# A change to a kernel

A Trainium2 kernel in raw Bass. Each change is traced through the code before it is run; then its result is given, and at the end why.

## The inputs

The reference program's inputs, by name, type and shape:

~~~text
L0_attn_inputs: float32 [16, 256, 128]
L0_attn_nu_log: float32 [128]
L0_attn_theta_log: float32 [128]
L0_attn_B_re: float32 [128, 128]
L0_attn_B_im: float32 [128, 128]
L0_attn_C_re: float32 [128, 128]
L0_attn_C_im: float32 [128, 128]
L0_attn_D_skip: float32 [128]
L0_ffn_gate_w: float32 [64, 128]
L0_ffn_gate_bias: float32 [64]
L0_ffn_Wg: float32 [64, 88, 128]
L0_ffn_Wu: float32 [64, 88, 128]
L0_ffn_Wd: float32 [64, 128, 88]
L0_ffn_Sg: float32 [176, 128]
L0_ffn_Su: float32 [176, 128]
L0_ffn_Sd: float32 [128, 176]
~~~

## The kernel

This version passes the check below. Parts that the changes do not touch are left out, as marked.

~~~python
from contextlib import ExitStack
import concourse.bass as bass
from concourse import mybir
F32 = mybir.dt.float32
F32R = mybir.dt.float32r
ALU = mybir.AluOpType
ACT = mybir.ActivationFunctionType
AX = mybir.AxisListType
P = 128
PI = 3.14159265358979
TWO_PI_A = 6.28125
TWO_PI_B = 2 * PI - TWO_PI_A
ROUND = 12582912.0
GONE = -3.0e38
LN_EPS = 1e-05
LRU_EPS = 1e-05
WEIGHT_EPS = 1e-20
ROUTED_SCALE = 2.5
TOP_GROUPS = 4
DVE_STEPS = ["stats", "mean_var", "xn", "choice", "pair_max", "quad_max", "quad_second", "group_max", "group_second",
             "group_score", "beats", "ties", "order", "rank", "group_mask", "masked", "masked_zero", "top8", "struck",
             "chosen", "chosen_sum", "sum_eps", "sum_inv", "weight", "weight_T"]
DRIVE_STEPS = ["in_im_sin", "in_im_cos", "in_re_cos", "in_re_sin", "scan_re", "scan_im"]
ACT_STEPS = ["x_T", "scores"]
NORM_STEPS = ["var_eps", "rstd"]
POOL_STEPS = ["skip", "turned_re", "turned_im", "re_cos", "im_sin", "h_re", "re_sin", "im_cos", "h_im"]
PE_STEPS = ["x_turn", "logits", "weight_turn"]
DRIVES = ["drive_im", "drive_re"]
POOL_SETUP = ["consts", "masks", "rates", "exponents", "powers", "one_e2", "one_e2_eps", "gamma"]
DVE_SETUP = ["gate_T", "angle", "turns", "whole_turns", "less_a", "less_b", "clamped", "size", "tables", "shared_lo", "lru_lo"]
ACT_SETUP = ["sin_cos", "shared_hi", "lru_hi"]
PE_SETUP = ["gate_turn", "shared_turn", "down_turn", "lru_turn"]
def after(eng, semaphore, steps, name, n=0):
    eng.wait_ge(semaphore, n * len(steps) + steps.index(name) + 1)
def build(nc, x, nu_log, theta_log, B_re, B_im, C_re, C_im, D_skip, gate_w, gate_bias,
          Wg, Wu, Wd, Sg, Su, Sd, out):
    BATCH, SEQ, D = x.shape
    E, I, _ = Wg.shape
    NG = 8
    PG = E // NG
    T = 512
    SUB = T // P
    NT = BATCH * SEQ // T
    NSEQ = T // SEQ
    R = P // E
    J = I // R
    SC = 2
    SH = Sg.shape[0] // SC
    U = J + SC
    LAG = 3
    HEAD = 5
    BUF = 2
    RING = 4
    LRU_AT = (36, 42)
    V = U + len(LRU_AT)
# ... lines 56 to 59 left out
    with ctx:
        def sb(name, shape, dt=F32):
            return ctx.enter_context(nc.sbuf_tensor(name, shape, dt))
        def pb(name):
            return ctx.enter_context(nc.psum_tensor(name, [P, 512], F32))
        def sem(name):
            return ctx.enter_context(nc.semaphore(name))
        with nc.sbuf_tensor("raw_wg", [P, J, D], F32) as raw_wg, nc.sbuf_tensor("raw_wu", [P, J, D], F32) as raw_wu, \
                nc.sbuf_tensor("raw_wd", [P, D, J], F32) as raw_wd:
# ... lines 69 to 86 left out
        before = sb("before", [P, NG, NG])
# ... lines 88 to 96 left out
        x_res = sb("x_res", [P, SUB, D])
        x_T = sb("x_T", [P, T])
        x_hi = sb("x_hi", [P, T], F32R)
        x_lo = sb("x_lo", [P, T], F32R)
        weight_T = sb("weight_T", [P, T])
        skip = sb("skip", [P, T])
        lru = sb("lru", [P, 4, T])
        small = sb("small", [P, 64])
        route = sb("route", [P, 7 * SUB * E])
        stats = small[:, 0:24].rearrange("p (s k) -> p s k", k=6)
        mv = small[:, 24:32].rearrange("p (s k) -> p s k", k=2)
        var_eps, rstd, w_sum, w_sum_eps, w_inv = (small[:, 32 + SUB * k:32 + SUB * (k + 1)] for k in range(5))
        h_parts = (lru[:, 0, :], lru[:, 2, :])
        y_T = lru[:, 0, :]
        (NU_LOG, THETA_LOG, DSKIP, NU, THETA, NEG_NU, DECAY, NEG_2NU, E2, ONE_E2, ONE_E2_EPS, GAMMA, BASE_E,
         HALF, HALF_PI) = range(15)
        def col(k):
            return cols[:, k:k + 1]
        def part(k):
            return route[:, k * SUB * E:(k + 1) * SUB * E]
        NSG = SUB * NG
        scores, choice = part(0), part(1)
        hi4, lo4 = (part(2)[:, k * NSG * 4:(k + 1) * NSG * 4].rearrange("p (g k) -> p g k", k=4) for k in range(2))
        hi2, mid2, low2, second2 = (part(3)[:, k * NSG * 2:(k + 1) * NSG * 2].rearrange("p (g k) -> p g k", k=2)
                                    for k in range(4))
        best, mid1, low1, second, score, rank, group_mask = (part(4)[:, k * NSG:(k + 1) * NSG] for k in range(7))
        top8 = part(4)[:, 7 * NSG:8 * NSG].rearrange("p (s k) -> p s k", k=8)
        beats, ties = (part(k).rearrange("p (g h) -> p g h", h=NG) for k in (5, 6))
        masked, masked_zero, struck, chosen = part(5), part(6), part(5), part(6)
        weight = route[:, 2 * SUB * E:4 * SUB * E].rearrange("p (s e r) -> p s e r", s=SUB, r=R)
        p_g = [pb(f"p_g{i}") for i in range(2)]
        p_u = [pb(f"p_u{i}") for i in range(2)]
        p_y = pb("p_y")
        p_a = pb("p_a")
        p_b = pb("p_b")
        p_c = pb("p_c")
        raw_lru = skip[:, :]
        x_res_flat = x_res[:, :, :].rearrange("p s d -> p (s d)")
        raw_gate = x_res_flat[0:E, 0:D]
        raw_sd = x_res_flat[:, D:D + SC * SH]
        raw_sg, raw_su = (lru[0:SH, k, SEQ:SEQ + SC * D].rearrange("p (c d) -> p c d", c=SC) for k in range(2))
        GROUP = 4
        groups = [(m, a) for a in range(0, J, GROUP) for m in range(2)]
        EARLY = 2
        turn_banks = [p_b, p_c]
        ROWS = 16
        pieces = range(0, D, ROWS)
        rates_in, gate_in, bias_in, lru_in, shared_in = (
            sem(s) for s in ("rates_in", "gate_in", "bias_in", "lru_in", "shared_in"))
        w_in = [sem(f"w_in{i}") for i in range(len(groups))]
        wd_in = [sem(f"wd_in{k}") for k in range(len(pieces))]
        x_loaded = sem("x_loaded")
        res_loaded = sem("res_loaded")
        stored = sem("stored")
        pool_setup, dve_setup, act_setup, pe_setup = (sem(f"{e}_setup") for e in ("pool", "dve", "act", "pe"))
        pool_step, dve_step, act_step, pe_step = (sem(f"{e}_step") for e in ("pool", "dve", "act", "pe"))
        pool_norm, pe_drive, dve_drive, x_hi_ready, x_lo_ready = (
            sem(s) for s in ("pool_norm", "pe_drive", "dve_drive", "x_hi_ready", "x_lo_ready"))
        w_turned, w_hi, w_lo = sem("w_turned"), sem("w_hi"), sem("w_lo")
        wd_hi, wd_lo = sem("wd_hi"), sem("wd_lo")
        g_ready, u_ready, silu_ready, up_ready, hid_ready, hi_ready, lo_ready, y_done = (
            sem(s) for s in ("g_ready", "u_ready", "silu_ready", "up_ready", "hid_ready", "hi_ready", "lo_ready",
                             "y_done"))
        y_moved, y_turned, out_ready = sem("y_moved"), sem("y_turned"), sem("out_ready")
        last_lo = sem("last_lo")
        def rows(j):
            return P if j >= SC else SH
        def half(n, h):
            return slice(h * n // 2, (h + 1) * n // 2)
        def place(j):
            return j + sum(j >= at for at in LRU_AT)
        lru_place = [at + r for r, at in enumerate(LRU_AT)]
        lru_behind = {at - 1: r for r, at in enumerate(LRU_AT)}
        def ring_free(eng, semaphore, n, q):
            if not first(n) or q >= RING:
                eng.wait_ge(semaphore, V * n + q - RING + 1)
        def first(n, tile=0):
            return isinstance(n, int) and n == tile
        def group_part(i, h):
            m, a = groups[i]
            return (wg, wu)[m][h][:, a * P:(a + GROUP) * P]
        def down_part(k, h):
            return wd[h][:, :].rearrange("p (j d) -> p d j", d=D)[:, pieces[k]:pieces[k] + ROWS, :]
        def raw_down(k):
            return raw_wd[:, pieces[k]:pieces[k] + ROWS, :]
        def turn_bank(i):
            return (p_g[1], p_u[1])[i] if i < EARLY else turn_banks[i % 2]
        turn_after = {j: i for j, i in enumerate(range(EARLY, 16))}
        turn_after.update({24 + 2 * k: i for k, i in enumerate(range(16, len(groups)))})
        block = ctx.enter_context(nc.Block())
        @block.sync
        def _(sp):
            sp.dma_start(x_in[:, :, :], x_tiles[0]).then_inc(x_loaded, 16)
            for k, v in ((NU_LOG, nu_log), (THETA_LOG, theta_log)):
                sp.dma_start(col(k), v.rearrange("(p o) -> p o", o=1)).then_inc(rates_in, 16)
            sp.dma_start(raw_gate, gate_w).then_inc(gate_in, 16)
            wide = [w.rearrange("e (r j) d -> (e r) j d", r=R) for w in (Wg, Wu)]
            def load_group(i):
                m, a = groups[i]
                sp.dma_start(raw_w[m][:, a:a + GROUP, :], wide[m][:, a:a + GROUP, :]).then_inc(w_in[i], 16)
            def load_down(k):
                d = pieces[k]
                for r in range(R):
                    sp.dma_start(raw_wd[r::R, d:d + ROWS, :],
                                 Wd[:, d:d + ROWS, r * J:(r + 1) * J]).then_inc(wd_in[k], 16)
            load_down(0)
            sp.dma_start(bias[:, :], gate_bias.partition_broadcast(P)).then_inc(bias_in, 16)
            load_group(0)
            load_group(1)
            load_down(1)
            for k, m in enumerate((B_re, B_im, C_re, C_im)):
                sp.dma_start(raw_lru[:, k * P:(k + 1) * P], m).then_inc(lru_in, 16)
            sp.dma_start(col(DSKIP), D_skip.rearrange("(p o) -> p o", o=1)).then_inc(lru_in, 16)
            load_down(2)
            sp.dma_start(raw_sg, Sg.rearrange("(c p) d -> p c d", c=SC)).then_inc(shared_in, 16)
            sp.dma_start(raw_su, Su.rearrange("(c p) d -> p c d", c=SC)).then_inc(shared_in, 16)
            sp.dma_start(raw_sd, Sd).then_inc(shared_in, 16)
            for k in range(3, len(pieces)):
                load_down(k)
            for i in range(EARLY, len(groups)):
                load_group(i)
            after(sp, pe_setup, PE_SETUP, "down_turn")
            sp.dma_start(x_res[:, :, :], x_tiles[0]).then_inc(res_loaded, 16)
            def store(n):
                sp.wait_ge(out_ready, n + 1)
                sp.dma_start(out_tiles[n], x_res[:, :, :]).then_inc(stored, 16)
            def load_x(n):
                after(sp, pe_step, PE_STEPS, "x_turn", n - 1)
                sp.dma_start(x_in[:, :, :], x_tiles[n]).then_inc(x_loaded, 16)
            def store_and_load_res(n):
                store(n)
                sp.wait_ge(stored, 16 * n + 16)
                sp.dma_start(x_res[:, :, :], x_tiles[n + 1]).then_inc(res_loaded, 16)
            load_x(1)
            with sp.Fori(0, NT - 2) as t:
                load_x(t + 2)
                store_and_load_res(t)
            store_and_load_res(NT - 2)
            for h in range(2):
                sp.wait_ge(out_ready, NT + h)
                sp.dma_start(out_tiles[NT - 1][:, half(SUB, h), :], x_res[:, half(SUB, h), :]).then_inc(stored, 16)
            sp.wait_ge(stored, 16 * (NT + 1))
        @block.gpsimd
        def _(pool):
            pool.memset(ident[:, :], 0.0)
            pool.memset(before[:, :, :], 1.0)
            pool.memset(minus_half[:, :], -0.5)
            pool.memset(eps[:, :], LN_EPS)
            pool.memset(col(BASE_E), 2.718281828459045)
            pool.memset(col(HALF), 0.5)
            pool.memset(col(HALF_PI), PI / 2)
            pool.iota(decay[:, :], [[1, SEQ]], base=0, channel_multiplier=0,
                      allow_small_or_imprecise_dtypes=True).then_inc(pool_setup, 1)
            after(pool, pool_setup, POOL_SETUP, "consts")
            pool.affine_select(out=ident[:, :], in_=ident[:, :], compare_op=ALU.not_equal, fill=1.0,
                               base=0, pattern=[[-1, P]], channel_multiplier=1)
            pool.affine_select(out=before[:, :, :], in_=before[:, :, :], compare_op=ALU.is_gt, fill=0.0,
                               base=0, pattern=[[1, NG], [-1, NG]], channel_multiplier=0).then_inc(pool_setup, 1)
            pool.wait_ge(rates_in, 32)
            pool.tensor_tensor(col(NU), col(BASE_E), col(NU_LOG), ALU.pow)
            pool.tensor_tensor(col(THETA), col(BASE_E), col(THETA_LOG), ALU.pow).then_inc(pool_setup, 1)
            def norm_scale(n):
                after(pool, dve_step, DVE_STEPS, "mean_var", n)
                pool.tensor_tensor(var_eps, mv[:, :, 1], eps[:, :], ALU.add).then_inc(pool_norm, 1)
                after(pool, pool_norm, NORM_STEPS, "var_eps", n)
                pool.tensor_tensor(rstd, var_eps, minus_half[:, :], ALU.pow).then_inc(pool_norm, 1)
# ... lines 263 to 275 left out
            def down_lo(k):
                pool.wait_ge(wd_hi, k + 1)
                pool.tensor_tensor(down_part(k, 1), raw_down(k),
                                   down_part(k, 0).bitcast(F32), ALU.subtract).then_inc(wd_lo, 1)
            def turned_re(n):
                after(pool, dve_drive, DRIVE_STEPS, "in_re_cos", n)
                pool.tensor_tensor(lru[:, 0, :], lru[:, 0, :], lru[:, 1, :], ALU.add).then_inc(pool_step, 1)
            def turned_im(n):
                after(pool, dve_drive, DRIVE_STEPS, "in_re_sin", n)
                pool.tensor_tensor(lru[:, 2, :], lru[:, 2, :], lru[:, 3, :], ALU.subtract).then_inc(pool_step, 1)
            def time(table):
                return table[:, :].unsqueeze(1).to_broadcast([P, NSEQ, SEQ])
            def by_time(a):
                return a.rearrange("p (s t) -> p s t", t=SEQ)
            def re_cos(n):
                after(pool, dve_drive, DRIVE_STEPS, "scan_re", n)
                pool.tensor_tensor(by_time(lru[:, 0, :]), by_time(lru[:, 1, :]), time(cos_t), ALU.mult).then_inc(pool_step, 1)
            def im_sin(n):
                after(pool, dve_drive, DRIVE_STEPS, "scan_im", n)
                pool.tensor_tensor(by_time(lru[:, 2, :]), by_time(lru[:, 3, :]), time(sin_t), ALU.mult).then_inc(pool_step, 1)
            def real_state(n):
                after(pool, pool_step, POOL_STEPS, "im_sin", n)
                pool.tensor_tensor(h_parts[0], lru[:, 0, :], lru[:, 2, :], ALU.subtract).then_inc(pool_step, 1)
            def re_sin(n):
                after(pool, pool_step, POOL_STEPS, "h_re", n)
                pool.tensor_tensor(by_time(lru[:, 2, :]), by_time(lru[:, 1, :]), time(sin_t), ALU.mult).then_inc(pool_step, 1)
            def im_cos(n):
                after(pool, pool_step, POOL_STEPS, "re_sin", n)
                pool.tensor_tensor(by_time(lru[:, 1, :]), by_time(lru[:, 3, :]), time(cos_t), ALU.mult).then_inc(pool_step, 1)
            def imaginary_state(n):
                after(pool, pool_step, POOL_STEPS, "im_cos", n)
                pool.tensor_tensor(h_parts[1], lru[:, 2, :], lru[:, 1, :], ALU.add).then_inc(pool_step, 1)
            def skipped(n):
                after(pool, act_step, ACT_STEPS, "x_T", n)
                if first(n):
                    after(pool, pe_setup, PE_SETUP, "lru_turn")
                    pool.wait_ge(lru_in, 16 * 5)
                else:
                    pool.wait_ge(y_moved, n)
                pool.tensor_tensor(skip[:, :], x_T[:, :], col(DSKIP).to_broadcast([P, T]), ALU.mult).then_inc(pool_step, 1)
            def lo(n, j):
                q, m = place(j), rows(j)
                if first(n, NT - 1) and j == U - 1:
                    return
                pool.wait_ge(hi_ready, V * n + q + 1)
                pool.tensor_tensor(hid_lo[0:m, q % RING, :], hid[0:m, q % RING, :],
# ... lines 322 to 330 left out
            def head(n):
                for j in range(HEAD):
                    lo(n, j)
                    if j == 2:
                        skipped(n)
            def rest(n, more):
                for j in range(HEAD, U):
                    lo(n, j)
                    if more and j == 8:
                        norm_scale(n + 1)
                    if j in recurrence:
                        recurrence[j](n)
            for k in range(len(pieces)):
                down_lo(k)
            pool.wait_ge(wd_lo, len(pieces))
            head(0)
            rest(0, True)
# ... lines 348 to 353 left out
        def _(act):
            act.preload_act_table(ACT.Sin)
            def sin_and_cos():
                after(act, dve_setup, DVE_SETUP, "size")
                act.activation(sin_t[:, :], lru[:, 2, 0:SEQ], ACT.Sin)
                act.activation(cos_t[:, :], lru[:, 3, 0:SEQ], ACT.Sin, scale=-1.0,
                               bias=col(HALF_PI)).then_inc(act_setup, 1)
            def lru_high():
                after(act, pe_setup, PE_SETUP, "lru_turn")
                act.copy(lru_w[0][:, 0:3 * P], p_a[:, 0:3 * P])
                act.activation(lru_w[0][:, 3 * P:4 * P], p_a[:, 3 * P:4 * P], ACT.Copy,
                               scale=-1.0).then_inc(act_setup, 1)
            def shared_high():
                after(act, pe_setup, PE_SETUP, "shared_turn")
                act.copy(sg[0][:, :], p_c[:, 0:SC * SH])
                act.copy(su[0][:, :], p_c[:, SC * SH:2 * SC * SH])
                after(act, pe_setup, PE_SETUP, "down_turn")
                act.copy(sd[0][:, :], p_y[0:SH, 0:SC * D]).then_inc(act_setup, 1)
            def x_transposed(n):
                after(act, pe_step, PE_STEPS, "x_turn", n)
                if not first(n):
                    after(act, pool_step, POOL_STEPS, "skip", n - 1)
                    act.wait_ge(x_lo_ready, n)
                act.copy(x_T[:, :], p_a[:, :]).then_inc(act_step, 1)
            def sigmoid(n):
                after(act, pe_step, PE_STEPS, "logits", n)
                if not first(n):
                    after(act, dve_step, DVE_STEPS, "chosen", n - 1)
                act.activation(scores, p_b[:, 0:SUB * E], ACT.Sigmoid).then_inc(act_step, 1)
            def x_high(n):
                after(act, act_step, ACT_STEPS, "x_T", n)
                if not first(n):
                    act.wait_ge(u_ready, U * n)
                act.copy(x_hi[:, :], x_T[:, :]).then_inc(x_hi_ready, 1)
            def silu(n, j):
                k, m = U * n + j, rows(j)
                act.wait_ge(g_ready, k + 1)
                act.activation(p_g[j % 2][0:m, :], p_g[j % 2][0:m, :], ACT.Silu).then_inc(silu_ready, 1)
            def hi(n, j):
                q, m = place(j), rows(j)
                act.wait_ge(hid_ready, U * n + j + 1)
                ring_free(act, y_done, n, q)
                act.copy(hid_hi[0:m, q % RING, :], hid[0:m, q % RING, :]).then_inc(hi_ready, 1)
                if j in lru_behind:
                    r = lru_behind[j]
                    q = lru_place[r]
                    after(act, pool_step, POOL_STEPS, ("h_re", "h_im")[r], n)
                    ring_free(act, y_done, n, q)
                    act.copy(hid_hi[:, q % RING, :], h_parts[r]).then_inc(hi_ready, 1)
            def group_hi(i):
                act.wait_ge(w_turned, i + 1)
                act.copy(group_part(i, 0), turn_bank(i)[:, :]).then_inc(w_hi, 1)
            def down_hi(k):
                act.wait_ge(wd_in[k], 16 * R)
                act.copy(down_part(k, 0), raw_down(k)).then_inc(wd_hi, 1)
            prepare = {14: x_transposed, 16: sigmoid}
            down_hi(0)
            x_transposed(0)
            x_high(0)
            sin_and_cos()
            sigmoid(0)
            down_hi(1)
            shared_high()
            group_hi(0)
            group_hi(1)
            down_hi(2)
            lru_high()
            act.preload_act_table(ACT.Silu)
            down_hi(3)
            silu(0, 0)
            down_hi(4)
            silu(0, 1)
            for k in range(5, len(pieces)):
                down_hi(k)
            for j in range(HEAD):
                if j >= 2:
                    silu(0, j)
                if j == 1:
                    act.wait_ge(wd_lo, (BUF + RING + 2) * T // (ROWS * J) + 1)
                if j == 3:
                    act.wait_ge(wd_lo, len(pieces))
                if j:
                    hi(0, j - 1)
                if j - 1 in turn_after:
                    group_hi(turn_after[j - 1])
            def rest(t, more):
                for j in range(HEAD, U):
                    silu(t, j)
                    if more and j == U - 1:
                        x_high(t + 1)
                    hi(t, j - 1)
                    if first(t) and j - 1 in turn_after:
                        group_hi(turn_after[j - 1])
                    if more and j in prepare:
                        prepare[j](t + 1)
            def head(t):
                silu(t + 1, 0)
                hi(t, U - 1)
                for j in range(1, HEAD):
                    silu(t + 1, j)
                    hi(t + 1, j - 1)
            rest(0, True)
            head(0)
            with act.Fori(1, NT - 1) as t:
                rest(t, True)
                head(t)
            rest(NT - 1, False)
            hi(NT - 1, U - 1)
        @block.vector
        def _(dve):
            setup_done = [0]
            def setup(ins):
                ins.then_inc(dve_setup, 1)
                setup_done[0] += 1
                dve.wait_ge(dve_setup, setup_done[0])
            def rotation():
                angle, turns, less = (lru[:, k, 0:SEQ] for k in range(3))
                size = lru[:, 3, 0:SEQ]
                after(dve, pool_setup, POOL_SETUP, "rates")
                setup(dve.tensor_scalar(angle, decay[:, :], col(THETA), None, ALU.mult))
                setup(dve.tensor_scalar(turns, angle, 1 / (2 * PI), ROUND, ALU.mult, ALU.add))
                setup(dve.tensor_scalar(turns, turns, ROUND, None, ALU.subtract))
                setup(dve.scalar_tensor_tensor(less, turns, -TWO_PI_A, angle, ALU.mult, ALU.add))
                setup(dve.scalar_tensor_tensor(less, turns, -TWO_PI_B, less, ALU.mult, ALU.add))
                setup(dve.tensor_scalar(less, less, 3.1415925, -3.1415925, ALU.min, ALU.max))
                setup(dve.scalar_tensor_tensor(size, less, -1.0, less, ALU.mult, ALU.max))
            def gate_in_place():
                after(dve, pe_setup, PE_SETUP, "gate_turn")
                setup(dve.tensor_copy(gate_T[:, :], p_c[:, 0:E]))
            def tables():
                after(dve, pool_setup, POOL_SETUP, "gamma")
                after(dve, act_setup, ACT_SETUP, "sin_cos")
                dve.tensor_scalar(gcos_t[:, :], cos_t[:, :], col(GAMMA), None, ALU.mult)
                dve.tensor_scalar(gsin_t[:, :], sin_t[:, :], col(GAMMA), None, ALU.mult)
                setup(dve.tensor_scalar(decay[:, :], decay[:, :], 0.0, col(DECAY), ALU.mult, ALU.add))
            def shared_low(n):
                after(dve, act_setup, ACT_SETUP, "shared_hi")
                dve.tensor_tensor(sg[1][:, :], p_c[:, 0:SC * SH], sg[0][:, :].bitcast(F32), ALU.subtract)
                dve.tensor_tensor(su[1][:, :], p_c[:, SC * SH:2 * SC * SH], su[0][:, :].bitcast(F32), ALU.subtract)
                dve.tensor_tensor(sd[1][:, :], p_y[0:SH, 0:SC * D], sd[0][:, :].bitcast(F32),
                                  ALU.subtract).then_inc(dve_setup, 1)
            def lru_low():
                after(dve, act_setup, ACT_SETUP, "lru_hi")
                hi_part, lo_part = lru_w
                dve.tensor_tensor(lo_part[:, 0:3 * P], p_a[:, 0:3 * P], hi_part[:, 0:3 * P].bitcast(F32), ALU.subtract)
                dve.scalar_tensor_tensor(lo_part[:, 3 * P:4 * P], p_a[:, 3 * P:4 * P], -1.0,
                                         hi_part[:, 3 * P:4 * P].bitcast(F32), ALU.mult,
                                         ALU.subtract).then_inc(dve_setup, 1)
            def group_lo(i):
                dve.wait_ge(w_hi, i + 1)
                dve.tensor_tensor(group_part(i, 1), turn_bank(i)[:, :], group_part(i, 0).bitcast(F32),
                                  ALU.subtract).then_inc(w_lo, 1)
            def time(table):
                return table[:, :].unsqueeze(1).to_broadcast([P, NSEQ, SEQ])
            def by_time(a):
                return a.rearrange("p (s t) -> p s t", t=SEQ)
            def done(name, n):
                after(dve, dve_step, DVE_STEPS, name, n)
            def norm_stats(n):
                dve.wait_ge(x_loaded, 16 * n + 16)
                for s in range(SUB):
                    last = dve.bn_stats(stats[:, s, :], x_in[:, s, :])
                last.then_inc(dve_step, 1)
            def norm_aggregate(n):
                for s in range(SUB):
                    last = dve.bn_aggr(mv[:, s, :], stats[:, s, :])
                last.then_inc(dve_step, 1)
            def normalise(n):
                after(dve, pool_norm, NORM_STEPS, "rstd", n)
                for s in range(SUB):
                    last = dve.tensor_scalar(x_in[:, s, :], x_in[:, s, :], mv[:, s, 0:1], rstd[:, s:s + 1],
                                             ALU.subtract, ALU.mult)
                last.then_inc(dve_step, 1)
            def in_re_cos(n):
                after(dve, pe_drive, DRIVES, "drive_re", n)
                dve.tensor_tensor(by_time(lru[:, 0, :]), by_time(p_a[:, :]), time(gcos_t), ALU.mult).then_inc(dve_drive, 1)
            def in_im_sin(n):
                after(dve, pe_drive, DRIVES, "drive_im", n)
                dve.tensor_tensor(by_time(lru[:, 1, :]), by_time(p_c[:, :]), time(gsin_t), ALU.mult).then_inc(dve_drive, 1)
            def in_im_cos(n):
                dve.tensor_tensor(by_time(lru[:, 2, :]), by_time(p_c[:, :]), time(gcos_t), ALU.mult).then_inc(dve_drive, 1)
            def in_re_sin(n):
                dve.tensor_tensor(by_time(lru[:, 3, :]), by_time(p_a[:, :]), time(gsin_t), ALU.mult).then_inc(dve_drive, 1)
            def scan_re(n):
                after(dve, pool_step, POOL_STEPS, "turned_re", n)
                scan(0)
            def scan_im(n):
                after(dve, pool_step, POOL_STEPS, "turned_im", n)
                scan(2)
            def scan(k):
                for s in range(NSEQ):
                    at = slice(s * SEQ, (s + 1) * SEQ)
                    last = dve.tensor_tensor_scan(lru[:, k + 1, at], decay[:, :], lru[:, k, at], 0.0,
                                                  ALU.mult, ALU.add)
                last.then_inc(dve_drive, 1)
            def choice_scores(n):
                after(dve, act_step, ACT_STEPS, "scores", n)
                if first(n):
                    dve.wait_ge(bias_in, 16)
                dve.tensor_tensor(choice.rearrange("p (s e) -> p s e", e=E),
                                  scores.rearrange("p (s e) -> p s e", e=E),
                                  bias[:, :].unsqueeze(1).to_broadcast([P, SUB, E]), ALU.add).then_inc(dve_step, 1)
            def pair_max(n):
                c = choice.rearrange("p (g k) -> p g k", k=PG)
                dve.tensor_tensor(hi4, c[:, :, 0:4], c[:, :, 4:8], ALU.max)
                dve.tensor_tensor(lo4, c[:, :, 0:4], c[:, :, 4:8], ALU.min).then_inc(dve_step, 1)
            def quad_max(n):
                dve.tensor_tensor(hi2, hi4[:, :, 0:2], hi4[:, :, 2:4], ALU.max)
                dve.tensor_tensor(mid2, hi4[:, :, 0:2], hi4[:, :, 2:4], ALU.min)
                dve.tensor_tensor(low2, lo4[:, :, 0:2], lo4[:, :, 2:4], ALU.max).then_inc(dve_step, 1)
            def quad_second(n):
                dve.tensor_tensor(second2, mid2, low2, ALU.max).then_inc(dve_step, 1)
            def group_max(n):
                dve.tensor_tensor(best, hi2[:, :, 0], hi2[:, :, 1], ALU.max)
                dve.tensor_tensor(mid1, hi2[:, :, 0], hi2[:, :, 1], ALU.min)
                dve.tensor_tensor(low1, second2[:, :, 0], second2[:, :, 1], ALU.max).then_inc(dve_step, 1)
            def group_second(n):
                dve.tensor_tensor(second, mid1, low1, ALU.max).then_inc(dve_step, 1)
            def group_score(n):
                dve.tensor_tensor(score, best, second, ALU.add).then_inc(dve_step, 1)
            def group_beats(n):
                other = score.rearrange("p (s g) -> p s g", g=NG).unsqueeze(2).to_broadcast([P, SUB, NG, NG])
                own = score.rearrange("p (s g) -> p s g", g=NG).unsqueeze(3).to_broadcast([P, SUB, NG, NG])
                b4, t4 = (a.rearrange("p (s g) h -> p s g h", s=SUB) for a in (beats, ties))
                dve.tensor_tensor(b4, other, own, ALU.is_gt)
                dve.tensor_tensor(t4, other, own, ALU.is_equal).then_inc(dve_step, 1)
            def group_ties(n):
                t3 = ties.rearrange("p (s g) h -> p s (g h)", s=SUB)
                prior = before[:, :, :].rearrange("p g h -> p (g h)").unsqueeze(1).to_broadcast([P, SUB, NG * NG])
                dve.tensor_tensor(t3, t3, prior, ALU.mult).then_inc(dve_step, 1)
            def group_order(n):
                t3 = ties.rearrange("p (s g) h -> p s (g h)", s=SUB)
                b3 = beats.rearrange("p (s g) h -> p s (g h)", s=SUB)
                dve.tensor_tensor(b3, b3, t3, ALU.add).then_inc(dve_step, 1)
            def group_rank(n):
                dve.tensor_reduce(rank, beats, AX.X, ALU.add).then_inc(dve_step, 1)
            def top_groups(n):
                dve.tensor_scalar(group_mask, rank, float(TOP_GROUPS), None, ALU.is_lt).then_inc(dve_step, 1)
            def mask(n):
                dve.tensor_tensor(masked.rearrange("p (g k) -> p g k", k=PG),
                                  choice.rearrange("p (g k) -> p g k", k=PG),
                                  group_mask.unsqueeze(2).to_broadcast([P, NSG, PG]), ALU.mult).then_inc(dve_step, 1)
            def mask_zero(n):
                dve.tensor_scalar(masked_zero, masked, 0.0, None, ALU.add).then_inc(dve_step, 1)
            def choose(n):
                for s in range(SUB):
                    last = dve.max(top8[:, s, :], masked_zero[:, s * E:(s + 1) * E])
                last.then_inc(dve_step, 1)
            def strike(n):
                for s in range(SUB):
                    last = dve.match_replace(struck[:, s * E:(s + 1) * E], top8[:, s, :],
                                             masked_zero[:, s * E:(s + 1) * E], GONE)
                last.then_inc(dve_step, 1)
            def chosen_scores(n):
                dve.scalar_tensor_tensor(chosen, struck, GONE / 2, scores, ALU.is_lt, ALU.mult).then_inc(dve_step, 1)
            def chosen_sum(n):
                dve.tensor_reduce(w_sum, chosen.rearrange("p (s e) -> p s e", e=E), AX.X, ALU.add).then_inc(dve_step, 1)
            def sum_eps(n):
                dve.tensor_scalar(w_sum_eps, w_sum, WEIGHT_EPS, None, ALU.add).then_inc(dve_step, 1)
            def sum_inv(n):
                dve.reciprocal(w_inv, w_sum_eps).then_inc(dve_step, 1)
            def weights(n):
                if not first(n):
                    after(dve, pe_step, PE_STEPS, "weight_turn", n - 1)
                for s in range(SUB):
                    last = dve.tensor_scalar(weight[:, s, :, :],
                                             chosen[:, s * E:(s + 1) * E].unsqueeze(2).to_broadcast([P, E, R]),
                                             w_inv[:, s:s + 1], ROUTED_SCALE, ALU.mult, ALU.mult)
                last.then_inc(dve_step, 1)
            def weight_in(n):
                after(dve, pe_step, PE_STEPS, "weight_turn", n)
                dve.tensor_copy(weight_T[:, :], p_b[:, :]).then_inc(dve_step, 1)
            def x_low(n):
                dve.wait_ge(x_hi_ready, n + 1)
                dve.tensor_tensor(x_lo[:, :], x_T[:, :], x_hi[:, :].bitcast(F32), ALU.subtract).then_inc(x_lo_ready, 1)
            def y_out(n):
                dve.wait_ge(y_done, V * n + V)
                after(dve, pool_step, POOL_STEPS, "skip", n)
                dve.tensor_tensor(y_T, p_y[:, :], skip[:, :], ALU.add).then_inc(y_moved, 1)
            def add_x(n):
                dve.wait_ge(y_turned, n + 1)
                dve.wait_ge(res_loaded, 16 * n + 16)
                dve.tensor_tensor(x_res[:, :, :], p_c[:, :].rearrange("p (s d) -> p s d", s=SUB), x_res[:, :, :],
                                  ALU.add).then_inc(out_ready, 1)
            between = {6: "stats", 7: "mean_var", 11: "xn", 22: "choice", 23: "pair_max", 24: "quad_max",
# ... lines 639 to 643 left out
            routing = {"stats": norm_stats, "mean_var": norm_aggregate, "xn": normalise, "choice": choice_scores,
# ... lines 645 to 648 left out
                       "struck": strike, "chosen": chosen_scores, "chosen_sum": chosen_sum, "sum_eps": sum_eps,
                       "sum_inv": sum_inv, "weight": weights, "weight_T": weight_in}
            def unit(n, j, more=False):
                k, m = U * n + j, rows(j)
                dve.wait_ge(u_ready, k + 1)
                up = up_w[0:m, j % BUF, :]
                if j >= SC:
                    ins = dve.tensor_tensor(up, p_u[j % 2][0:m, :], weight_T[0:m, :], ALU.mult)
                else:
                    ins = dve.tensor_copy(up, p_u[j % 2][0:m, :])
                ins.then_inc(up_ready, 1)
                if more and j - 1 in behind:
                    done(behind[j - 1], n + 1)
                step = between.get(j) if more else None
                if step == "x_lo":
                    x_low(n + 1)
                elif step:
                    routing[step](n + 1)
                if j in recurrence:
                    recurrence[j](n)
                if j == 0 and not first(n):
                    weight_in(n)
                dve.wait_ge(up_ready, k + 1)
                dve.wait_ge(silu_ready, k + 1)
                ring_free(dve, lo_ready, n, place(j))
                dve.tensor_tensor(hid[0:m, place(j) % RING, :], p_g[j % 2][0:m, :], up_w[0:m, j % BUF, :],
                                  ALU.mult).then_inc(hid_ready, 1)
                if step in routing:
                    done(step, n + 1)
                if j == 0 and not first(n):
                    done("weight_T", n)
                if more and j in behind:
                    routing[behind[j]](n + 1)
            def steps(*names, meanwhile=()):
                for name in names:
                    routing[name](0)
                    if name == names[-1]:
                        for f, *args in meanwhile:
                            f(*args)
                    done(name, 0)
            steps("stats", "mean_var", "xn")
            gate_in_place()
            rotation()
            tables()
            steps("choice", "pair_max", "quad_max", meanwhile=[(x_low, 0)])
            steps("quad_second", "group_max", meanwhile=[(shared_low, 0)])
            steps("group_second", meanwhile=[(group_lo, 0)])
            steps("group_score", "beats", meanwhile=[(group_lo, 1)])
            steps("ties", "order", "rank", "group_mask", "masked", "masked_zero", "top8", "struck")
            dve.wait_ge(wd_lo, (BUF + 1) * T // (ROWS * J) + 1)
            unit(0, 0)
            steps("chosen", "chosen_sum", "sum_eps", "sum_inv", "weight", meanwhile=[(unit, 0, 1)])
            steps("weight_T")
            for j in range(HEAD):
                if j == 2:
                    dve.wait_ge(wd_lo, (BUF + RING) * T // (ROWS * J) + 1)
                if j >= 2:
                    unit(0, j)
                if j == 0:
                    lru_low()
                if j - 1 in turn_after:
                    group_lo(turn_after[j - 1])
            def rest(t, more):
                for j in range(HEAD, U):
                    unit(t, j, more)
                    if first(t) and j - 1 in turn_after:
                        group_lo(turn_after[j - 1])
            def head(t):
                for j in range(HEAD):
                    unit(t + 1, j)
                    if j == 1:
                        y_out(t)
                    if j == 4:
                        add_x(t)
            rest(0, True)
            head(0)
            with dve.Fori(1, NT - 1) as t:
                rest(t, True)
                head(t)
            rest(NT - 1, False)
            q = place(U - 1) % RING
            dve.wait_ge(hi_ready, V * NT)
            dve.tensor_tensor(hid_lo[:, q, :], hid[:, q, :], hid_hi[:, q, :].bitcast(F32),
                              ALU.subtract).then_inc(last_lo, 1)
            dve.wait_ge(y_done, V * NT)
            after(dve, pool_step, POOL_STEPS, "skip", NT - 1)
            for h in range(2):
                dve.tensor_tensor(y_T[:, half(T, h)], p_y[:, half(T, h)], skip[:, half(T, h)],
                                  ALU.add).then_inc(y_moved, 1)
            dve.wait_ge(res_loaded, 16 * NT)
            for h in range(2):
                dve.wait_ge(y_turned, NT + h)
                dve.tensor_tensor(x_res[:, half(SUB, h), :],
                                  (p_c, p_a)[h][:, 0:T // 2].rearrange("p (s d) -> p s d", s=SUB // 2),
                                  x_res[:, half(SUB, h), :], ALU.add).then_inc(out_ready, 1)
        @block.tensor
        def _(pe):
            after(pe, pool_setup, POOL_SETUP, "masks")
            pe.wait_ge(gate_in, 16)
            pe.transpose(p_c[:, 0:E], raw_gate, ident[0:E, 0:E]).then_inc(pe_setup, 1)
            def lru_turn():
                pe.wait_ge(lru_in, 16 * 5)
                for k in range(4):
                    last = pe.transpose(p_a[:, k * P:(k + 1) * P], raw_lru[:, k * P:(k + 1) * P], ident[:, :])
                last.then_inc(pe_setup, 1)
            def shared_turn():
                pe.wait_ge(shared_in, 16 * 3)
                for k, raw in enumerate((raw_sg, raw_su)):
                    for c in range(SC):
                        at = (k * SC + c) * SH
                        last = pe.transpose(p_c[:, at:at + SH], raw[:, c, :], ident[0:SH, 0:SH])
                last.then_inc(pe_setup, 1)
                for c in range(SC):
                    last = pe.transpose(p_y[0:SH, c * D:(c + 1) * D], raw_sd[:, c * SH:(c + 1) * SH], ident[:, :])
                last.then_inc(pe_setup, 1)
            def group_turn(i):
                m, a = groups[i]
                pe.wait_ge(w_in[i], 16)
                if i >= EARLY:
                    if i < EARLY + 2:
                        if turn_bank(i) is p_b:
                            after(pe, dve_step, DVE_STEPS, "weight_T", 0)
                        else:
                            after(pe, dve_setup, DVE_SETUP, "shared_lo")
                    else:
                        pe.wait_ge(w_lo, i - 1)
                    if i >= 16:
                        after(pe, act_step, ACT_STEPS, "scores", 1)
                        after(pe, dve_drive, DRIVE_STEPS, "in_im_cos", 0)
                for c in range(GROUP):
                    last = pe.transpose(turn_bank(i)[:, c * P:(c + 1) * P],
                                        raw_w[m][:, a + c, :], ident[:, :])
                last.then_inc(w_turned, 1)
            def x_turn(n):
                after(pe, dve_step, DVE_STEPS, "xn", n)
                if first(n, 1):
                    after(pe, dve_setup, DVE_SETUP, "lru_lo")
                elif not first(n):
                    after(pe, dve_drive, DRIVE_STEPS, "in_re_sin", n - 2)
                for s in range(SUB):
                    last = pe.transpose(p_a[:, s * P:(s + 1) * P], x_in[:, s, :], ident[:, :])
                last.then_inc(pe_step, 1)
            def logits(n):
                after(pe, act_step, ACT_STEPS, "x_T", n)
                if first(n):
                    after(pe, dve_setup, DVE_SETUP, "gate_T")
                elif first(n, 1):
                    pe.wait_ge(w_lo, 16)
                else:
                    after(pe, dve_step, DVE_STEPS, "weight_T", n - 1)
                for s in range(SUB):
                    last = pe.matmul(p_b[:, s * E:(s + 1) * E], x_T[:, s * P:(s + 1) * P], gate_T[:, :],
                                     start=True, stop=True)
                last.then_inc(pe_step, 1)
            def drive(n, k, bank):
                b_hi, b_lo = (w[:, k * P:(k + 1) * P] for w in lru_w)
                pe.matmul(bank[:, :], b_lo, x_hi[:, :], start=True, stop=False)
                pe.matmul(bank[:, :], b_hi, x_hi[:, :], start=False, stop=False)
                pe.matmul(bank[:, :], b_hi, x_lo[:, :], start=False, stop=True).then_inc(pe_drive, 1)
            def drive_im(n):
                if first(n):
                    pe.wait_ge(w_lo, 16)
                else:
                    pe.wait_ge(out_ready, n)
                drive(n, 1, p_c)
            def drive_re(n):
                after(pe, act_step, ACT_STEPS, "x_T", n if first(n, NT - 1) else n + 1)
                drive(n, 0, p_a)
            def weight_turn(n):
                after(pe, dve_step, DVE_STEPS, "weight", n)
                if first(n, 1):
                    pe.wait_ge(w_lo, len(groups))
                for s in range(SUB):
                    last = pe.transpose(p_b[:, s * P:(s + 1) * P],
                                        weight[:, s, :, :].rearrange("p e r -> p (e r)"), ident[:, :])
                last.then_inc(pe_step, 1)
            def up(n, j):
                k, m = U * n + j, rows(j)
                if j == 0:
                    pe.wait_ge(x_hi_ready, n + 1)
                if first(n) and j == 0:
                    after(pe, dve_setup, DVE_SETUP, "shared_lo")
                if first(n) and j == 1:
                    pe.wait_ge(w_lo, EARLY)
                if first(n) and j >= SC and (j - SC) % GROUP == 0:
                    pe.wait_ge(w_lo, 2 * ((j - SC) // GROUP + 1))
                for bank, (w, s), ready in ((p_g[j % 2], (wg, sg), g_ready), (p_u[j % 2], (wu, su), u_ready)):
                    if j >= SC:
                        w_hi_, w_lo_ = (a[:, (j - SC) * P:(j - SC + 1) * P] for a in w)
                    else:
                        w_hi_, w_lo_ = (a[:, j * SH:(j + 1) * SH] for a in s)
                    if not (first(n) and j < 2):
                        pe.wait_ge(hid_ready if ready is g_ready else up_ready, k - 1)
                    pe.matmul(bank[0:m, :], w_lo_, x_hi[:, :], start=True, stop=False)
                    pe.matmul(bank[0:m, :], w_hi_, x_hi[:, :], start=False, stop=False)
                    if j == 0 and ready is g_ready:
                        pe.wait_ge(x_lo_ready, n + 1)
                    pe.matmul(bank[0:m, :], w_hi_, x_lo[:, :], start=False, stop=True).then_inc(ready, 1)
            def down(n, j):
                q, m = place(j), rows(j)
                if j == 0 and first(n):
                    pe.wait_ge(wd_lo, len(pieces))
                if j == 0 and not first(n):
                    pe.wait_ge(y_moved, n)
                if j >= SC:
                    weights = [a[:, (j - SC) * D:(j - SC + 1) * D] for a in wd]
                else:
                    weights = [a[:, j * D:(j + 1) * D] for a in sd]
                join(n, q, m, weights)
                if j in lru_behind:
                    r = lru_behind[j]
                    join(n, lru_place[r], P, [a[:, (2 + r) * P:(3 + r) * P] for a in lru_w])
            def join(n, q, m, weights):
                w_hi_, w_lo_ = weights
                h_hi_, h_lo_ = hid_hi[0:m, q % RING, :], hid_lo[0:m, q % RING, :]
                if first(n, NT - 1) and q == V - 1:
                    pe.wait_ge(last_lo, 1)
                else:
                    pe.wait_ge(lo_ready, V * n + q + 1)
                pe.matmul(p_y[:, :], w_lo_, h_hi_, start=(q == 0), stop=False)
                pe.matmul(p_y[:, :], w_hi_, h_hi_, start=False, stop=False)
                pe.matmul(p_y[:, :], w_hi_, h_lo_, start=False, stop=(q == V - 1)).then_inc(y_done, 1)
            def y_turn(n):
                pe.wait_ge(y_moved, n + 1)
                for s in range(SUB):
                    last = pe.transpose(p_c[:, s * P:(s + 1) * P], y_T[:, s * P:(s + 1) * P], ident[:, :])
                last.then_inc(y_turned, 1)
            prepare = {13: x_turn, 15: logits, 43: weight_turn}
            recurrence = {16: drive_im, 17: drive_re}
            x_turn(0)
            logits(0)
            group_turn(0)
            group_turn(1)
            shared_turn()
            lru_turn()
            up(0, 0)
            up(0, 1)
            weight_turn(0)
            for j in range(HEAD):
                if j >= 2:
                    up(0, j)
                if j >= LAG:
                    down(0, j - LAG)
                if j in turn_after:
                    group_turn(turn_after[j])
            def rest(t, more):
                for j in range(HEAD, U):
                    up(t, j)
                    down(t, j - LAG)
                    if first(t) and j in turn_after:
                        group_turn(turn_after[j])
                    if more and j in prepare:
                        prepare[j](t + 1)
                    if j in recurrence:
                        recurrence[j](t)
                down(t, U - 3)
            def head(t):
                up(t + 1, 0)
                down(t, U - 2)
                up(t + 1, 1)
                down(t, U - 1)
                up(t + 1, 2)
                up(t + 1, 3)
                down(t + 1, 0)
                up(t + 1, 4)
                down(t + 1, 1)
                y_turn(t)
            rest(0, True)
            head(0)
            with pe.Fori(1, NT - 1) as t:
                rest(t, True)
                head(t)
            rest(NT - 1, False)
            down(NT - 1, U - 2)
            down(NT - 1, U - 1)
            for h in range(2):
                pe.wait_ge(y_moved, NT + h)
                for s in range(SUB // 2):
                    at = (h * SUB // 2 + s) * P
                    last = pe.transpose((p_c, p_a)[h][:, s * P:(s + 1) * P], y_T[:, at:at + P], ident[:, :])
                last.then_inc(y_turned, 1)
_INS = ['L0_attn_inputs', 'L0_attn_nu_log', 'L0_attn_theta_log', 'L0_attn_B_re', 'L0_attn_B_im', 'L0_attn_C_re',
        'L0_attn_C_im', 'L0_attn_D_skip', 'L0_ffn_gate_w', 'L0_ffn_gate_bias', 'L0_ffn_Wg', 'L0_ffn_Wu', 'L0_ffn_Wd',
        'L0_ffn_Sg', 'L0_ffn_Su', 'L0_ffn_Sd']
_OUTS = [((16, 256, 128), 'float32')]
def kernel(**inputs):
# ... lines 935 to 940 left out
    for name in _INS:
        a = _np.ascontiguousarray(inputs[name])
        arrays[f"in_{name}_dram"] = a
        args.append(nc.dram_tensor(f"in_{name}_dram", a.shape, _mybir.dt.from_np(a.dtype), kind="ExternalInput").ap())
    for i, (shape, dtype) in enumerate(_OUTS):
        dt = _mybir.dt.from_np(_np.dtype(dtype))
        args.append(nc.dram_tensor(f"out_{i}_dram", shape, dt, kind="ExternalOutput").ap())
    build(nc, *args)
    r = _run(nc, [arrays], core_ids=[0])
    return r.results[0]["out_0_dram"]
~~~

## The check

Each version is built for the chip and then run in the instruction-level simulator with its race detector on. The run must end, and the outputs must be finite and agree with the reference within bounds. A version can fail by a data race, a semaphore race, a deadlock, NaN or inf, wrong values, a read of memory that it has not written, or a refusal by the build. The simulator fills memory that was never written with NaN and refuses most reads of bytes that still belong to an earlier tile. The race detector takes semaphore waits and drains, with what follows from them, as order. Queue order serves between TensorE's matmuls and transposes, except in the row-tile case below; on another engine it does not order a compute instruction's write after an earlier compute instruction's read, whatever the distance. It also counts as data races, when nothing orders them, two engines on one PSUM bank and 32-partition quadrant, reads included; two matmuls from different row tiles of one tiling mode into one bank and quadrant; and two Pool instructions in which different Q7 cores both read or both write the same 16 partitions, the cores being counted from each operand's start partition. A wait on an engine's compute instruction covers its earlier compute instructions. Most reads of SBUF or PSUM bytes last written under another tensor's name are refused, padding included.

## Change 1, to the kernel above

~~~diff
--- before.py
+++ after.py
@@ -137,8 +137,9 @@
         raw_sg, raw_su = (lru[0:SH, k, SEQ:SEQ + SC * D].rearrange("p (c d) -> p c d", c=SC) for k in range(2))
         GROUP = 4
         groups = [(m, a) for a in range(0, J, GROUP) for m in range(2)]
-        EARLY = 2
-        turn_banks = [p_b, p_c]
+        EARLY = 3
+        turn_banks = [p_g[1], p_u[1]]
+        later_banks = [p_c, p_b]
         ROWS = 16
         pieces = range(0, D, ROWS)
         rates_in, gate_in, bias_in, lru_in, shared_in = (
@@ -180,7 +181,7 @@
         def raw_down(k):
             return raw_wd[:, pieces[k]:pieces[k] + ROWS, :]
         def turn_bank(i):
-            return (p_g[1], p_u[1])[i] if i < EARLY else turn_banks[i % 2]
+            return turn_banks[i] if i < 2 else later_banks[i % 2]
         turn_after = {j: i for j, i in enumerate(range(EARLY, 16))}
         turn_after.update({24 + 2 * k: i for k, i in enumerate(range(16, len(groups)))})
         block = ctx.enter_context(nc.Block())
@@ -213,7 +214,9 @@
             sp.dma_start(raw_sd, Sd).then_inc(shared_in, 16)
             for k in range(3, len(pieces)):
                 load_down(k)
-            for i in range(EARLY, len(groups)):
+                if k == 5:
+                    load_group(2)
+            for i in range(3, len(groups)):
                 load_group(i)
             after(sp, pe_setup, PE_SETUP, "down_turn")
             sp.dma_start(x_res[:, :, :], x_tiles[0]).then_inc(res_loaded, 16)
@@ -423,7 +426,9 @@
             silu(0, 0)
             down_hi(4)
             silu(0, 1)
-            for k in range(5, len(pieces)):
+            down_hi(5)
+            group_hi(2)
+            for k in range(6, len(pieces)):
                 down_hi(k)
             for j in range(HEAD):
                 if j >= 2:
@@ -701,6 +706,7 @@
             steps("weight_T")
             for j in range(HEAD):
                 if j == 2:
+                    group_lo(2)
                     dve.wait_ge(wd_lo, (BUF + RING) * T // (ROWS * J) + 1)
                 if j >= 2:
                     unit(0, j)
@@ -764,12 +770,11 @@
             def group_turn(i):
                 m, a = groups[i]
                 pe.wait_ge(w_in[i], 16)
-                if i >= EARLY:
-                    if i < EARLY + 2:
-                        if turn_bank(i) is p_b:
-                            after(pe, dve_step, DVE_STEPS, "weight_T", 0)
-                        else:
-                            after(pe, dve_setup, DVE_SETUP, "shared_lo")
+                if i >= 2:
+                    if i == 2:
+                        after(pe, dve_setup, DVE_SETUP, "shared_lo")
+                    elif i == 3:
+                        after(pe, dve_step, DVE_STEPS, "weight_T", 0)
                     else:
                         pe.wait_ge(w_lo, i - 1)
                     if i >= 16:
@@ -829,7 +834,7 @@
                 if first(n) and j == 0:
                     after(pe, dve_setup, DVE_SETUP, "shared_lo")
                 if first(n) and j == 1:
-                    pe.wait_ge(w_lo, EARLY)
+                    pe.wait_ge(w_lo, 2)
                 if first(n) and j >= SC and (j - SC) % GROUP == 0:
                     pe.wait_ge(w_lo, 2 * ((j - SC) // GROUP + 1))
                 for bank, (w, s), ready in ((p_g[j % 2], (wg, sg), g_ready), (p_u[j % 2], (wu, su), u_ready)):
@@ -883,9 +888,11 @@
             lru_turn()
             up(0, 0)
             up(0, 1)
+            group_turn(2)
+            up(0, 2)
             weight_turn(0)
             for j in range(HEAD):
-                if j >= 2:
+                if j >= 3:
                     up(0, j)
                 if j >= LAG:
                     down(0, j - LAG)
~~~

### Trace

1. Hunks in the diff's order.
 - Banks: `EARLY` 2→3; `turn_banks` becomes `[p_g[1], p_u[1]]`; `later_banks = [p_c, p_b]` is new.
 - `turn_bank(i)`: groups 0, 1 on p_g[1], p_u[1]; from 2 on, even on p_c and odd on p_b (before: even p_b, odd p_c). `turn_after` shifts through `EARLY`.
 - SP queue: `load_group(2)` goes after `load_down(5)`; the rest start at 3. Semaphores `w_in[i]`.
 - ACT: `down_hi(5)`, `group_hi(2)`, then `down_hi(6)` onward. Semaphores `w_turned`, `w_hi`, `wd_hi`.
 - DVE: `group_lo(2)` at `j == 2` in the first-tile loop. Semaphore `w_lo`.
 - PE `group_turn`: i == 2 waits on "shared_lo", i == 3 on "weight_T", the rest on `w_lo >= i - 1`.
 - PE `up`: the j == 1 wait becomes the literal 2.
 - PE start: `group_turn(2)` and `up(0, 2)` before `weight_turn(0)`; the loop's `up` starts at j = 3.

2. Tables by hand. `enumerate(range(EARLY, 16))` was 0→2, 1→3, …, 13→15. It is now 0→3, 1→4, 2→5, …, 12→15. The second part still starts 24→16, 26→17. Each group from 3 on has one slot, and group 2 is placed explicitly on PE, ACT and DVE. No group is lost or doubled.

3. SP queue. `for k in range(3, len(pieces))` has k = 3..7, as D = 128 and ROWS = 16, so `if k == 5` is met once. Groups 0, 1, 2 and 3 onward are each loaded once, each with its own `w_in[i]`, and no SP wait stands before group 2. `raw_w` is bound in omitted lines, but its use is unchanged. `pe.wait_ge(w_in[i], 16)` closes the read.

4. `group_turn(2)` on p_c. Could it overwrite the shared weights still being read? It waits on dve_setup "shared_lo"; that instruction is the last of three DVE ones, behind `after(dve, act_setup, ACT_SETUP, "shared_hi")`. A wait on an engine's compute instruction covers its earlier compute instructions, so the ACT and DVE reads of p_c, as well as the earlier gate copy, are finished.

5. Early `up(0, 2)`. It writes p_g[0] after `hid_ready >= 1` and p_u[0] after `up_ready >= 1`, with k = 2. Both come from `unit(0, 0)`, which DVE runs before "chosen" and which needs nothing from `weight_turn(0)`. Its weights are columns 0:128 of groups 0 and 1, behind `w_lo >= 2`. `weight_turn(0)` itself writes p_b, which only `logits(0)` used; the routing result depends on its ACT read. No cycle and no overwrite here.

6. Could ACT's `group_hi(2)` hang? It needs `w_turned >= 3`. PE issues `group_turn(2)` after `up(0, 1)`, which needs `w_lo >= 2` from `group_lo(0)` and `group_lo(1)`; those come before `unit(0, 0)` in DVE. ACT has already issued `group_hi(0)`, `group_hi(1)`, `shared_high` and both silus. `unit(0, 0)` waits for a few down pieces, (3·512)//(16·J)+1. J is at least 42, because `prepare` has a slot at 43 below U, so that count is at most 3, and pieces 0..4 are issued before. ACT then goes on to pieces 6 and 7. This part moves forward.

7. First-tile loop on DVE, after `steps("weight_T")`:
 - j = 0: `lru_low()`; `j - 1` = -1 has no entry.
 - j = 1: no unit; `j - 1` = 0 is in `turn_after`, giving `group_lo(3)`.
 - j = 2: `group_lo(2)` first, then the `wd_lo` wait, `unit(0, 2)`, and `group_lo(4)`.
 So `w_lo` counts: group 0 →1, group 1 →2, **group 3 →3**, group 2 →4, group 4 →5. The order of increments no longer matches the group numbers.

8. The same stretch on ACT: `group_hi(2)` makes `w_hi` 3; loop j = 1 runs `group_hi(3)`, making it 4. `group_lo(3)` waits for `w_hi >= 4`, so it can run. `group_lo(2)` waits for `w_hi >= 3`, already met. Neither hangs.

9. The same stretch on PE: j = 0 runs `group_turn(3)` into p_b after "weight_T"; the DVE copy out of p_b is then finished. j = 1 runs `group_turn(4)`: i = 4 gives `pe.wait_ge(w_lo, 3)` and `turn_bank(4)` = `later_banks[0]` = p_c. That is group 2's bank. Does `w_lo >= 3` mean that group 2 has been read by DVE? By step 7 the third increment comes from `group_lo(3)`, while `group_lo(2)` is issued after it. So the transposes write all of p_c while DVE's `tensor_tensor(group_part(2, 1), turn_bank(2)[:, :], ...)` may still be reading it.

10. Is there another order between them? At j = 1 PE has no `up` (now only j >= 3) and no `down` (LAG = 3). The only waits at `group_turn(4)` are `w_in[4]`, a DMA unrelated to DVE, and `w_lo >= 3`. Nothing DVE waits on before `group_lo(2)` comes from `group_turn(4)` either: it needs only `w_hi >= 3`. ACT's read of p_c is safe, since `group_lo(3)` waited for `w_hi >= 4`. DVE's read is ordered neither way. The two accesses also share one PSUM bank in all four quadrants; the Trainium skill, in "PSUM — Partial Sum Buffer", says that a TensorE write and a VectorE access there at once raise PSUM_COLLISION.

11. Remaining places. `group_turn(5)` into p_b waits for `w_lo >= 4`, which includes group 3. From then on counts agree: `w_lo >= i - 1` covers group i - 2. `up(0, 6)` waits for `w_lo >= 4`, which is groups 0..3. `group_lo(15)` runs at DVE j = 13, so `w_lo >= 16` at `logits(1)` and `drive_im(0)` can be met. Groups 16 on swap p_b and p_c by parity, and both waits, "scores" and "in_im_cos", apply to each. `weight_turn(1)` waits for all groups. No hang appears.

12. Weighing. All increments of `w_lo` come from one engine in queue order, so this is no semaphore race. Wrong low weight parts could follow from the overwrite, but the unordered access itself is met first, in tile 0 before `up(0, 3)`, and exists on every schedule. The forecast is a data race on p_c between the transposes of `group_turn(4)` and the DVE read in `group_lo(2)`.

Verdict before the run: it fails with a data race (chance of passing: 3 in 100).

### Result

The version failed with a data race.

~~~text
PsumBankConflict: PSUM bank conflict (core 0): PE WRITE(p_c) and the earlier DVE READ(p_c) both use PSUM bank 7, partitions 0-31, and nothing orders them: the earlier instruction is DVE instruction #74 and engine PE is only synchronized with DVE instructions through #73.
Prior Instruction I-1859 : DVE TensorTensor wait:S[w_hi]>=3 out=[dt.float32r@wg_lo_set+512:[[5632, 128], [1, 512]]] in=[dt.float32@p_c_set:[[512, 128], [1, 512]], dt.float32@wg_hi_set+512:[[5632, 128], [1, 512]]] op=AluOpType.subtract  update:S[w_lo]++1
Current Instruction I-3303 :  PE Matmult wait:S[w_lo]>=3 out=[dt.float32@p_c_set:[[512, 128], [1, 128]]] in=[dt.float32@ident_set:[[128, 128], [1, 128]], dt.float32@raw_wg_set+1024:[[5632, 128], [1, 128]]] start_tensor_calc=True stop_tensor_calc=True is_transpose=True tile_size=(128, 128) tile_position=(0, 0) 
~~~

## Trying a fix

Step 9 found this: the PE write waiting for w_lo>=3 is `group_turn(4)`, and DVE #74 is `group_lo(2)`, whose own increment is the fourth. PE is covered only through #73, `group_lo(3)`. `group_lo(2)` must precede `group_lo(3)`, making every count match its group.

~~~diff
--- before.py
+++ after.py
@@ -706,6 +706,7 @@
             steps("weight_T")
             for j in range(HEAD):
+                if j == 1:
+                    group_lo(2)
                 if j == 2:
-                    group_lo(2)
                     dve.wait_ge(wd_lo, (BUF + RING) * T // (ROWS * J) + 1)
                 if j >= 2:
~~~

At j = 1 DVE now issues `group_lo(2)` and then `group_lo(3)`, so `w_lo >= 3` covers the read of p_c. The earlier `w_hi >= 3` wait needs only `group_turn(2)` and `down_hi(5)`, both issued without help from a later DVE step, so no cycle appears. The remaining risk is a fault hidden by the first one, in the shifted groups, the exchanged banks p_b and p_c or the left-out lines; the counts through group 21 seem consistent. Chance of passing: 92 in 100.

The patched version passed the check.

The run confirms the order on DVE: with `group_lo(2)` before `group_lo(3)`, no race or hang remains in the simulator; the patched version was not run on a chip. The patch cures the fault and gives up no part of the change. "must precede" is too strong: `group_turn(4)` could instead wait for `w_lo >= 4`. "needs only" is too: `group_hi(2)` also stands behind `silu(0, 1)` in ACT's queue.

## Why change 1 failed

A wait for a count covers a group only if that group's increment is among the first that many on DVE. `pe.wait_ge(w_lo, i - 1)` takes a number for the end of group i - 2, and at i = 4 the first three increments were those of groups 0, 1 and 3. The original kernel was safe because every `group_lo` ran in index order. On a chip, a TensorE write beside a VectorE read in one bank and quadrant raises `PSUM_COLLISION`, and the read mostly gets wrong data.

The trace in hindsight. Step 7 decided it by writing out the DVE order 0, 1, 3, 2, 4, and steps 9 and 10 hold. Step 6's bound on J recounts: the message's row of 5632 elements is 44 × 128, so J = 44 and the wait is 1536 // 704 + 1 = 3. The message settles the doubt whether anything else orders PE behind that read: nothing does. The wrong low weight parts that step 12 mentions would be a consequence of the same overlap; the patched version removes it. Step 3 noted that `raw_w` is bound in left-out lines, but the verdict did not rest on it. The passing run of the patched version bears out step 11: the check finds no second fault behind the first.

To carry over. When one item of a numbered pipeline is pulled out of its table and placed by hand, write out the order of increments on the engine that counts, and check that each wait on that count still covers what it guards, such as the last reader of a bank about to be rewritten.
